# A change to a kernel

A Trainium2 kernel in raw Bass. Each change is traced through the code before it is run; then its result is given, and at the end why.

## The inputs

From the reference program:

~~~python
kernel_name = 'mk_adaln_ffn_d1_seqx_r2_2e9d1d'
~~~

The reference program's inputs, by name, type and shape:

~~~text
x: float32 [8, 512, 2048]
itok_B_0_23: int32 [8]
L0_cond_W: float32 [2048, 2048]
L0_cond_b: float32 [2048]
L0_cond_lora_As: float32 [32, 2048, 16]
L0_cond_lora_Bs: float32 [32, 16, 2048]
L0_ffn_route_w: float32 [8, 2048]
L0_ffn_A: float32 [8, 16, 2048]
L0_ffn_Bw: float32 [8, 2048, 16]
~~~

## The kernel

This version passes the check below.

~~~python
from contextlib import ExitStack
import concourse.bass as bass
from concourse import mybir
ALU = mybir.AluOpType
ACT = mybir.ActivationFunctionType
AX_X = mybir.AxisListType.X
F32 = mybir.dt.float32
F32R = mybir.dt.float32r
I32 = mybir.dt.int32
P = 128
GROUP = 32
NGROUPS = P // GROUP
def adaln_ffn(nc, xT, slot_of, head, W, PT, bias, loraA, loraB, BwT, outT):
    NPIECES, _, PIECE = xT.shape
    NWB, NWH, _, WO, WI = W.shape
    NB = slot_of.shape[1]
    C = NWH * WO
    NP2 = C // 2
    NQ = NPIECES // NB
    PC = C // NQ
    T = PIECE // PC
    E = 8
    R = 16
    ER = E * R
    PN = ER + E
    SCALING = 32 / R
    NSLOTS = loraA.shape[0]
    BIAS_ROW = E + R
    STACK = 3 * GROUP
    HALF = P // 2
    TURNS = HALF // E
    XN = E + PN
    JUDGES = HALF + GROUP
    XRING = 12
    WRING = 8
    SRING = 4
    NWP = NWB * NWH
    NHEAD = head.shape[0]
    HO = WO // NHEAD
    HEAD_W = HO * WI
    PT_PARTS = [(4, 8), (8, 12), (12, 16)]
    NPT = len(PT_PARTS)
    PT_AFTER = {3: 0, 6: 1, 9: 2}
    OPEN = NWB // 2
    ORDER = [(blk, part) for part in range(NWH) for blk in range(OPEN)] + [
        (blk, part) for blk in range(OPEN, NWB) for part in range(NWH)]
    DONE = [max(n for n in range(NWP) if ORDER[n][0] == blk) + 1 for blk in range(NWB)]
    assert ER == P and WI == 2 * P and NWB == NP2 and NB * R == P and BIAS_ROW < GROUP
    ctx = ExitStack()
    with ctx:
        def sb(name, shape, dt=F32, scope=ctx):
            return scope.enter_context(nc.sbuf_tensor(name, shape, dt))
        def psum(name, shape):
            return ctx.enter_context(nc.psum_tensor(name, shape, F32))
        def sem(name):
            return ctx.enter_context(nc.semaphore(name))
        phase1 = ExitStack()
        w_ring = sb("w_ring", [P, WRING, WO, WI], F32, phase1)
        phase1.close()
        x_hi = sb("x_hi", [P, SRING, 2, T], F32R)
        x_lo = sb("x_lo", [P, SRING, 2, T], F32R)
        assert WRING == 2 * SRING and WO * WI == 2 * T
        x_ring = sb("x_ring", [P, XRING, PIECE])
        lb = x_ring[:, 8, :].rearrange("p (b c r) -> p b c r", b=NB, c=C)
        bw_raw = x_ring[:, 9, :]
        lb_cols = x_ring[:, 11, :].rearrange("p (c b r) -> p c b r", b=NB, c=C)
        EARLY = (8, 9, 11)
        phase1 = ExitStack()
        pt = sb("pt", [P, C - WO, PN], F32, phase1)
        head_sb = sb("head_sb", [P, NHEAD, HEAD_W + HO * PN], F32, phase1)
        g_a = sb("g_a", [GROUP, NB, XN], F32, phase1)
        pb = sb("pb", [1, XN], F32, phase1)
        warm = sb("warm", [P, P], mybir.dt.bfloat16, phase1)
        beats0 = sb("beats0", [P, 2, E], F32, phase1)
        phase1.close()
        e_top = sb("e_top", [2 * GROUP, T])
        e_two = sb("e_two", [2 * GROUP, T])
        e_odd = sb("e_odd", [GROUP, T])
        e_sum = sb("e_sum", [GROUP, T])
        wh_hi = [sb(f"wh_hi{i}", [P, T], F32R) for i in range(2)]
        wh_lo = [sb(f"wh_lo{i}", [P, T], F32R) for i in range(2)]
        wh = sb("wh", [P, T])
        assert C * PN + HO * NHEAD * WI + NB * XN + XN + 2 * E + P // 2 <= 9 * T, "the second lot covers the first"
        bp = sb("bp", [P, XN])
        ones = sb("ones", [P, P])
        pb_sum = [sb(f"pb_sum{i}", [P, PN]) for i in range(2)]
        bias_sb = sb("bias_sb", [P, C])
        e_bias = sb("e_bias", [2 * GROUP, 1])
        slots = sb("slots", [1, NB], I32)
        m_hi = sb("m_hi", [P, C, ER], F32R)
        m_lo = sb("m_lo", [P, C, ER], F32R)
        ext = [sb(f"ext{i}", [P, C, GROUP]) for i in range(2)]
        la = sb("la", [P, NB, C, R])
        bw_hi = sb("bw_hi", [P, C * P], F32R)
        bw_lo = sb("bw_lo", [P, C * P], F32R)
        g_st = sb("g_st", [STACK, NB, 2, ER], F32R)
        def upper(ap):
            return ap[:, :, 0:E].unsqueeze(2).broadcast_to([ap.shape[0], ap.shape[1], TURNS, E])
        def lower(ap):
            view = upper(ap[:, :, 1:1 + E])
            return bass.AP(view.tensor, view.offset, [view.ap[0], view.ap[1], [1, TURNS], view.ap[3]])
        def turns(ap):
            return ap.rearrange("p b (k e) -> p b k e", e=E)
        G_PARTS = ((g_a[:, :, XN - ER:XN], lambda st: st[:, :, 0, :]),
                   (upper(g_a[:, :, :]), lambda st: turns(st[:, :, 1, 0:HALF])),
                   (lower(g_a[:, :, :]), lambda st: turns(st[:, :, 1, HALF:ER])))
        beats = sb("beats", [P, ER], F32R)
        sb("space", [P, HALF])
        e_st = sb("e_st", [STACK, T], F32R)
        ahead = sb("ahead", [P, T], F32R)
        bank_e = psum("bank_e", [P, T])
        bank_h = psum("bank_h", [P, T])
        bank_r = psum("bank_r", [P, T])
        bank_l = psum("bank_l", [P, T])
        bank_out = [psum(f"bank_out{i}", [P, 2, T]) for i in range(2)]
        d_slots, d_bias, d_bw, d_lb, d_la0, d_la = (sem(n) for n in ("d_slots", "d_bias", "d_bw", "d_lb", "d_la0", "d_la"))
        d_pt = [sem(f"d_pt{i}") for i in range(NPT)]
        d_head = [sem(f"d_head{h}") for h in range(NHEAD)]
        d_w_half = sem("d_w_half")
        d_w = [sem(f"d_w{i}") for i in range(WRING)]
        d_x = [sem(f"d_x{i}") for i in range(XRING)]
        d_out = [sem(f"d_out{i}") for i in range(XRING)]
        d_last = sem("d_last")
        d_g = sem("d_g")
        g_zero, g_const, g_lb, g_ext = sem("g_zero"), sem("g_const"), sem("g_lb"), sem("g_ext")
        t_pb, t_bp, t_w = (sem(n) for n in ("t_pb", "t_bp", "t_w"))
        t_ext, t_main, t_log, t_stack, t_count, t_out = (
            sem(n) for n in ("t_ext", "t_main", "t_log", "t_stack", "t_count", "t_out"))
        a_beats, a_bp, a_ghi, a_bw, a_m = (sem(n) for n in ("a_beats", "a_bp", "a_ghi", "a_bw", "a_m"))
        a_xhi, a_top, a_odd, a_ehi, a_log, a_wh = (sem(n) for n in ("a_xhi", "a_top", "a_odd", "a_ehi", "a_log", "a_wh"))
        v_warm, v_pb, v_glo, v_bw, v_m, v_xlo, v_two, v_sum, v_elo, v_ahead, v_w, v_wh, v_whlo, v_out = (
            sem(n) for n in ("v_warm", "v_pb", "v_glo", "v_bw", "v_m", "v_xlo", "v_two", "v_sum", "v_elo", "v_ahead", "v_w", "v_wh", "v_whlo", "v_out"))
        UNITS = [(b, 0, T) for b in range(NB - 1)] + [(NB - 1, t, T // 2) for t in (0, T // 2)]
        NU = len(UNITS)
        HELD = [2] * (NU - 1) + [3]
        def pt_chunk(c):
            if c >= WO:
                return pt[:, c - WO, :]
            at = HEAD_W + c % HO * PN
            return head_sb[:, c // HO, at:at + PN]
        def w_chunk(n, o, i):
            if n > 0:
                return w_ring[:, n % WRING, o, i * P:(i + 1) * P]
            at = o % HO * WI + i * P
            return head_sb[:, o // HO, at:at + P]
        def loads_in_slot(n):
            return n // WRING + (1 if n % WRING else 0)
        def leads(u):
            return UNITS[u][1] == 0
        def short(u):
            return UNITS[u][2] < T
        def x_landed(eng, k):
            eng.wait_ge(d_x[k % XRING], 16 * (k // XRING + 1))
        def x_piece(u, j):
            b, t0, nt = UNITS[u]
            return NQ * b + (C * t0 + 2 * nt * j) // PIECE
        def x_pair(u, j):
            nt = UNITS[u][2]
            at = 2 * nt * j % PIECE
            return x_ring[:, x_piece(u, j) % XRING, at:at + 2 * nt].rearrange("p (c t) -> p c t", c=2)
        def x_pieces(b, c):
            nt = UNITS[b][2]
            return [(C * t0 + nt * c) // PIECE + NQ * b for t0 in range(0, T, nt)]
        def x_chunk(b, c):
            if UNITS[b][2] == T:
                return x_pair(b, c // 2)[:, c % 2, :]
            first, parts = NQ * b % XRING, T // UNITS[b][2]
            whole = x_ring[:, first:first + NQ, :].rearrange("p (f q) (c t) -> p f (q c) t", f=parts, t=UNITS[b][2])
            return whole[:, :, c, :]
        WARM_UP = 8
        LB_AT = 6
        BW_AT = 19
        BP_AT = 20
        EHI_AT, ELO_AT = 1, 1
        LOG_AT, COPY_AT, AHEAD_AT, COUNT_AT, W_AT = 3, 4, 5, 6, 7
        ZEROED = 5
        CONSTS = 1 + 2 + 1 + 2 * (E - 1) + E
        def w_banks(blk):
            if blk == 2:
                return [(bank_e, 4, 1), (bank_h, 5, 1)]
            if blk == 3:
                return [(bank_r, 6, 1), (bank_l, 7, 1)]
            return [(bank_out[blk % 2], 2 * blk, 2)]
        M_LOTS = [sum(len(w_banks(b)) for b in range(blk + 1)) for blk in range(NWB)]
        def out_banks(u, j):
            nt = UNITS[u][2]
            if nt == T:
                return bank_out[j % 2][:, :, :]
            return bank_out[j // 2 % 2][:, j % 2, :].rearrange("p (i t) -> p i t", i=2)
        def last_banks(i):
            return bank_h[:, 0:UNITS[-1][2]] if i == 1 else out_banks(NU - 1, NP2 - 1)[:, 0, :]
        def pairs_added(u, j):
            if UNITS[u][2] == T:
                return NP2 * u + j - 1
            if UNITS[u - 1][2] == T and j < 4:
                return NP2 * u - 1 + j // 2
            return NP2 * u + j - 3
        def store_single(eng, i):
            u, j = NU - 1, NP2 - 1
            nt = UNITS[u][2]
            at = 2 * nt * j % PIECE + i * nt
            k = x_piece(u, j)
            eng.wait_ge(v_out, NP2 * NU - 1 + i + 1)
            eng.dma_start(outT[k, :, at:at + nt], x_ring[:, k % XRING, at:at + nt]).then_inc(d_last, 16)
        def store_pair(eng, u, j):
            nt = UNITS[u][2]
            at = 2 * nt * j % PIECE
            k = x_piece(u, j)
            eng.wait_ge(v_out, NP2 * u + j + 1)
            eng.dma_start(outT[k, :, at:at + 2 * nt], x_ring[:, k % XRING, at:at + 2 * nt]).then_inc(d_last, 16)
        block = ctx.enter_context(nc.Block())
        @block.sync
        def _(sp):
            def load_w(n):
                if n > WRING:
                    sp.wait_ge(t_w, n - WRING + 1)
                blk, part = ORDER[n]
                if n == 0:
                    for h in range(NHEAD):
                        sp.dma_start(head_sb[:, h, :], head[h]).then_inc(d_head[h], 16)
                elif n == 1:
                    sp.dma_start(w_ring[:, n, 0:WO // 2, :], W[blk, part, :, 0:WO // 2, :]).then_inc(d_w_half, 16)
                    sp.dma_start(w_ring[:, n, WO // 2:WO, :], W[blk, part, :, WO // 2:WO, :]).then_inc(d_w[n], 16)
                else:
                    sp.dma_start(w_ring[:, n % WRING, :, :], W[blk, part]).then_inc(d_w[n % WRING], 16)
            def load_x(k):
                slot = k % XRING
                if k >= XRING:
                    sp.wait_ge(d_out[slot], 16 * (k // XRING))
                elif slot in EARLY:
                    sp.wait_ge(t_bp, 1)
                    sp.wait_ge(v_bw, 1)
                sp.dma_start(x_ring[:, slot, :], xT[k]).then_inc(d_x[slot], 16)
            def store(k):
                sp.wait_ge(v_out, (k + 1) * (PC // 2))
                sp.dma_start(outT[k], x_ring[:, k % XRING, :]).then_inc(d_out[k % XRING], 16)
            for n in range(NWP):
                load_w(n)
                if n in PT_AFTER:
                    k = PT_AFTER[n]
                    c0, c1 = PT_PARTS[k]
                    sp.dma_start(pt[:, c0 - WO:c1 - WO, :], PT[:, c0:c1, :]).then_inc(d_pt[k], 16)
                if n == 7:
                    sp.dma_start(bias_sb[:, :], bias).then_inc(d_bias, 16)
                if n == BW_AT:
                    sp.dma_start(bw_raw, BwT).then_inc(d_bw, 16)
                if n >= NWP - 4 * NQ and n % 4 == 3:
                    load_x((n - NWP + 4 * NQ) // 4)
            for k in range(NQ, XRING):
                load_x(k)
            LAG = 2
            LAST = NPIECES - NQ
            for k in range(LAST):
                store(k)
                if k >= LAG and k - LAG + XRING < NPIECES:
                    load_x(k - LAG + XRING)
            for u in range(NB - 1, NU):
                for j in range(NP2):
                    if u < NU - 1 or j % 2 == 0:
                        store_pair(sp, u, j)
            store_single(sp, 1)
            for s in range(XRING):
                sp.wait_ge(d_out[s], 16 * len(range(s, LAST, XRING)))
            sp.wait_ge(d_last, 16 * (NP2 * (NU - NB + 1) + 1))
        @block.gpsimd
        def _(pool):
            zeroed = (e_bias[:, :], g_a[:, :, :], ext[0][:, :, :], ext[1][:, :, :])
            for t in zeroed:
                pool.memset(t, 0.0).then_inc(g_zero, 1)
            pool.memset(ones[:, :], 1.0).then_inc(g_const, 1)
            pool.memset(beats0[:, :, :], 0.0).then_inc(g_zero, 1)
            pool.wait_ge(g_zero, ZEROED)
            def select(ap, keep, value, base, pattern, channel=1):
                pool.affine_select(out=ap, in_=ap, compare_op=keep, fill=value, base=base,
                                   pattern=pattern, channel_multiplier=channel).then_inc(g_const, 1)
            select(e_bias[:, :], ALU.not_equal, 1.0, -BIAS_ROW, [[0, 1]])
            for twice in range(2):
                select(g_a[:, :, twice * E:(twice + 1) * E], ALU.not_equal, 1.0, 0, [[0, NB], [-1, E]])
            for k in range(TURNS - 1):
                n = k + 1
                if k >= 1:
                    pool.wait_ge(g_const, 4 + 2 * k)
                select(beats0[:, :, E - n:E], ALU.not_equal, 1.0, -(TURNS * k + E - n), [[0, 2], [-1, n]])
                pool.wait_ge(g_const, 4 + 2 * k + 1)
                select(beats0[:, :, 0:n], ALU.not_equal, -1.0, -(TURNS * k + E - n), [[0, 2], [-1, n]])
            for e in range(E):
                pool.wait_ge(g_const, 4 + 2 * (E - 1) + e)
                select(beats0[:, :, e:e + 1], ALU.not_equal, 0.5 - e, -HALF, [[0, 2], [0, 1]])
            pool.wait_ge(d_lb, 16 * NB)
            pool.tensor_copy(lb_cols, lb.rearrange("p b c r -> p c b r")).then_inc(g_lb, 1)
            def load_ext(b):
                if b == 2:
                    pool.wait_ge(d_la, 16 * (NB - 2))
                if b >= 2:
                    pool.wait_ge(t_ext, b - 1)
                pool.tensor_copy(ext[b % 2][:, :, E:E + R], la[:, b, :, :]).then_inc(g_ext, 1)
            pool.wait_ge(d_la0, 16 * 2)
            for b in range(NB):
                load_ext(b)
        @block.scalar
        def _(act):
            act.dma_start(slots[:, :], slot_of).then_inc(d_slots, 16)
            act.wait_ge(d_slots, 16)
            slot = [act.value_load(slots[0:1, b:b + 1], min_val=0, max_val=NSLOTS - 1) for b in range(NB)]
            def load_a(b0, b1):
                for b in range(b0, b1):
                    act.dma_start(la[:, b, :, :].rearrange("p c r -> p (c r)"),
                                  loraA[bass.ds(slot[b], 1), :, :].rearrange("s p n -> p (s n)")).then_inc(
                                      d_la0 if b < 2 else d_la, 16)
            def copy(out, in_, done):
                act.activation(out, in_, ACT.Copy).then_inc(done, 1)
            def m_block(n):
                act.wait_ge(t_w, DONE[n])
                for bank, c, k in w_banks(n):
                    sums = bank[:, :, 0:PN] if k == 2 else bank[:, 0:PN].unsqueeze(1)
                    copy(m_hi[:, c:c + k, :], sums[:, :, E:PN], a_m)
                    for i in range(2):
                        copy(ext[i][:, c:c + k, 0:E], sums[:, :, 0:E], a_m)
            def split_hi(u, j):
                b, _, nt = UNITS[u]
                g = NP2 * u + j
                if u == 0 and j < SRING:
                    act.wait_ge(t_w, NWP - WRING + j + 1)
                elif g >= SRING:
                    act.wait_ge(t_main, g - SRING + 1)
                x_landed(act, x_piece(u, j))
                copy(x_hi[:, g % SRING, :, 0:nt], x_pair(u, j), a_xhi)
            act.wait_ge(g_zero, ZEROED)
            for n in range(NWB):
                if n == 0:
                    act.wait_ge(t_w, LB_AT)
                    for b in range(NB):
                        act.dma_start(lb[:, b, :, :].rearrange("p c r -> p (c r)"),
                                      loraB[bass.ds(slot[b], 1), :, :].rearrange("s p n -> p (s n)")).then_inc(d_lb, 16)
                    load_a(0, 2)
                if n == BP_AT // NWH:
                    act.wait_ge(t_bp, 1)
                    act.activation(bp[:, E:XN], bank_l[:, 0:PN], ACT.Copy, scale=float(SCALING)).then_inc(a_bp, 1)
                    act.activation(bp[:, 0:E], bank_l[:, 0:E], ACT.Copy, scale=float(SCALING)).then_inc(a_bp, 1)
                    act.wait_ge(t_pb, 1)
                    copy(pb[:, E:XN], bank_r[0:1, 0:PN], a_bp)
                    copy(pb[:, 0:E], bank_r[0:1, 0:E], a_bp)
                    act.wait_ge(a_bp, 4)
                    act.wait_ge(g_const, 4)
                    for b in range(NB):
                        act.dma_start(g_a[E:E + R, b, :], bp[b * R:(b + 1) * R, :]).then_inc(d_g, 16)
                    act.dma_start(g_a[BIAS_ROW:BIAS_ROW + 1, :, :], pb[:, :].unsqueeze(1).broadcast_to([1, NB, XN])).then_inc(d_g, 16)
                    load_a(2, NB)
                if n == NWB - 2:
                    act.wait_ge(d_g, 16 * (NB + 1))
                    for part, form in G_PARTS:
                        for i in range(2):
                            copy(form(g_st[i * GROUP:(i + 1) * GROUP, :, :, :]), part, a_ghi)
                    act.wait_ge(g_const, CONSTS)
                    judge, verdict = beats0[:, :, :].rearrange("p b e -> p (b e)").unsqueeze(1), beats[:, :].unsqueeze(1)
                    copy(turns(verdict[:, :, 0:HALF]), upper(judge), a_beats)
                    copy(turns(verdict[:, :, HALF:ER]), lower(judge), a_beats)
                    copy(ahead[HALF:JUDGES, :], ones[HALF:JUDGES, 0:1].broadcast_to([GROUP, T]), a_beats)
                if n == NWB - 3:
                    act.wait_ge(d_bw, 16)
                    copy(bw_hi[:, :], bw_raw, a_bw)
                if n == NWB - 1:
                    for j in range(SRING):
                        split_hi(0, j)
                m_block(n)
            for u, (b, t0, nt) in enumerate(UNITS):
                if leads(u):
                    act.wait_ge(t_ext, b + 1)
                    if b >= 1:
                        act.wait_ge(v_two, b)
                    act.activation(e_top[:, :], bank_e[2 * GROUP:4 * GROUP, :], ACT.Identity,
                                   bias=e_bias[:, 0:1]).then_inc(a_top, 1)
                for j in range(NP2):
                    if j < 2 and short(u):
                        split_hi(u, SRING + j)
                    if j == 0 and leads(u):
                        act.wait_ge(v_two, b + 1)
                        if b >= 1:
                            act.wait_ge(v_sum, b)
                        copy(e_odd[:, :], e_two[GROUP:2 * GROUP, :], a_odd)
                    if j == EHI_AT and leads(u):
                        act.wait_ge(v_sum, b + 1)
                        if b >= 1:
                            act.wait_ge(t_stack, b)
                        copy(e_st[0:GROUP, :], e_sum[:, :], a_ehi)
                        copy(e_st[2 * GROUP:3 * GROUP, :], e_sum[:, :], a_ehi)
                    if j == COPY_AT and leads(u):
                        act.wait_ge(t_log, b + 1)
                        if b >= 1:
                            act.wait_ge(v_whlo, b)
                        copy(wh[:, :], bank_l[:, :], a_log)
                    if j < SRING:
                        if j >= 2 or not short(u):
                            split_hi(u, SRING + j)
                    elif u + 1 < NU:
                        split_hi(u + 1, j - SRING)
                act.wait_ge(v_wh, u + 1)
                if u >= 2:
                    act.wait_ge(t_out, NP2 * (u - 1))
                copy(wh_hi[u % 2][:, 0:nt], wh[:, t0:t0 + nt], a_wh)
            for j in range(1, NP2 - 1, 2):
                store_pair(act, NU - 1, j)
            store_single(act, 0)
        @block.vector
        def _(dve):
            def sub(out, a, b, done):
                dve.tensor_tensor(out, a, b, ALU.subtract).then_inc(done, 1)
            def m_block(n):
                for i, (bank, c, k) in enumerate(w_banks(n)):
                    sums = bank[:, :, 0:PN] if k == 2 else bank[:, 0:PN].unsqueeze(1)
                    dve.wait_ge(a_m, 3 * (M_LOTS[n] - len(w_banks(n)) + i + 1))
                    sub(m_lo[:, c:c + k, :], sums[:, :, E:PN], m_hi[:, c:c + k, :], v_m)
            def split_lo(u, j):
                nt = UNITS[u][2]
                g = NP2 * u + j
                if u == 0 and j < SRING:
                    dve.wait_ge(t_w, NWP - SRING + j + 1)
                elif g >= SRING:
                    dve.wait_ge(t_main, g - SRING + 1)
                dve.wait_ge(a_xhi, g + 1)
                sub(x_lo[:, g % SRING, :, 0:nt], x_pair(u, j), x_hi[:, g % SRING, :, 0:nt], v_xlo)
            dve.memset(warm[:, :], 0.0).then_inc(v_warm, 1)
            dve.wait_ge(d_bias, 16)
            for c in range(C):
                if c < WO and c % HO == 0:
                    dve.wait_ge(d_head[c // HO], 16)
                for k in range(NPT):
                    if c == PT_PARTS[k][0]:
                        dve.wait_ge(d_pt[k], 16)
                if c == 0:
                    dve.tensor_scalar(pb_sum[0][:, :], pt_chunk(0), bias_sb[:, 0:1], None, ALU.mult).then_inc(v_pb, 1)
                else:
                    dve.wait_ge(v_pb, c)
                    dve.scalar_tensor_tensor(out=pb_sum[c % 2][:, :], in0=pt_chunk(c), scalar=bias_sb[:, c:c + 1],
                                             in1=pb_sum[(c - 1) % 2][:, :], op0=ALU.mult, op1=ALU.add).then_inc(v_pb, 1)
            for n in range(NWB):
                if n == NWB - 2:
                    for k, (part, form) in enumerate(G_PARTS):
                        dve.wait_ge(a_ghi, 2 * k + 1)
                        sub(form(g_st[2 * GROUP:3 * GROUP, :, :, :]), part, form(g_st[0:GROUP, :, :, :]), v_glo)
                if n == NWB - 3:
                    dve.wait_ge(a_bw, 1)
                    sub(bw_lo[:, :], bw_raw, bw_hi[:, :], v_bw)
                if n == NWB - 1:
                    for j in range(SRING - 1):
                        split_lo(0, j)
                m_block(n)
            def sum_two(b):
                dve.wait_ge(a_top, b + 1)
                if b >= 1:
                    dve.wait_ge(a_odd, b)
                dve.tensor_tensor(e_two[:, :], bank_e[0:2 * GROUP, :], e_top[:, :], ALU.add).then_inc(v_two, 1)
            def sum_all(b):
                dve.wait_ge(a_odd, b + 1)
                if b >= 1:
                    dve.wait_ge(a_ehi, 2 * b)
                dve.tensor_tensor(e_sum[:, :], e_two[0:GROUP, :], e_odd[:, :], ALU.add).then_inc(v_sum, 1)
            def split_e(b):
                dve.wait_ge(a_ehi, 2 * b + 1)
                if b >= 1:
                    dve.wait_ge(t_stack, b)
                sub(e_st[GROUP:2 * GROUP, :], e_sum[:, :], e_st[0:GROUP, :], v_elo)
            def compare(b):
                dve.wait_ge(a_log, b + 1)
                if b >= 1:
                    dve.wait_ge(t_count, b)
                dve.tensor_tensor(ahead[0:HALF, :], wh[0:HALF, :], bank_l[HALF:P, :], ALU.is_gt).then_inc(v_ahead, 1)
            def weight(b):
                dve.wait_ge(t_count, b + 1)
                dve.scalar_tensor_tensor(out=wh[:, :], in0=bank_r[:, :], scalar=0.0, in1=wh[:, :],
                                         op0=ALU.is_ge, op1=ALU.mult).then_inc(v_w, 1)
            def weigh(u):
                b, t0, nt = UNITS[u]
                dve.wait_ge(t_main, NP2 * (u + 1))
                dve.wait_ge(v_w, b + 1)
                dve.tensor_tensor(wh[:, t0:t0 + nt], bank_h[:, 0:nt], wh[:, t0:t0 + nt], ALU.mult).then_inc(v_wh, 1)
            def weigh_lo(u):
                _, t0, nt = UNITS[u]
                dve.wait_ge(a_wh, u + 1)
                if u >= 2:
                    dve.wait_ge(t_out, NP2 * (u - 1))
                sub(wh_lo[u % 2][:, 0:nt], wh[:, t0:t0 + nt], wh_hi[u % 2][:, 0:nt], v_whlo)
            def add_x(u, j):
                x = x_pair(u, j)
                dve.wait_ge(t_out, NP2 * u + j + 1)
                dve.tensor_tensor(x, out_banks(u, j), x, ALU.add).then_inc(v_out, 1)
            dve.wait_ge(g_const, CONSTS)
            split_lo(0, SRING - 1)
            for u, (b, _, _) in enumerate(UNITS):
                for j in range(NP2):
                    if j == 0 and leads(u):
                        sum_two(b)
                    if j < 2 and short(u):
                        split_lo(u, SRING + j)
                    if j == 0 and leads(u):
                        sum_all(b)
                    if j == ELO_AT and leads(u):
                        split_e(b)
                    if j == (AHEAD_AT if u >= 1 else COPY_AT) and leads(u):
                        compare(b)
                    if j == W_AT and leads(u):
                        weight(b)
                        if u == 0:
                            weigh(u)
                    if j < SRING:
                        if j >= 2 or not short(u):
                            split_lo(u, SRING + j)
                    elif u + 1 < NU:
                        split_lo(u + 1, j - SRING)
                    if u >= 1 and 1 <= j <= NP2 - HELD[u]:
                        add_x(u - 1, j - 1)
                if u >= 1:
                    weigh(u)
                    add_x(u - 1, NP2 - HELD[u])
                weigh_lo(u)
                if u >= 1:
                    for j in range(NP2 - HELD[u] + 1, NP2):
                        add_x(u - 1, j)
            for j in range(NP2 - 1):
                add_x(NU - 1, j)
            for i in range(2):
                x = x_pair(NU - 1, NP2 - 1)[:, i, :]
                dve.wait_ge(t_out, NP2 * NU - 1 + i + 1)
                dve.tensor_tensor(x, last_banks(i), x, ALU.add).then_inc(v_out, 1)
        @block.tensor
        def _(pe):
            mm = pe.matmul
            def w_piece(n):
                blk, part = ORDER[n]
                if part == 0 and blk >= OPEN:
                    pe.wait_ge(v_m, M_LOTS[blk - OPEN if blk < OPEN + 2 else blk - 2])
                cuts = {0: range(0, WO + 1, HO), 1: (0, WO // 2, WO)}.get(n, (0, WO))
                for o0, o1 in zip(cuts, cuts[1:]):
                    if n == 0:
                        pe.wait_ge(d_head[o0 // HO], 16)
                    elif o1 < WO:
                        pe.wait_ge(d_w_half, 16)
                    else:
                        pe.wait_ge(d_w[n % WRING], 16 * loads_in_slot(n))
                    for i in range(2):
                        bank = w_banks(blk)[i][0][:, 0:PN] if len(w_banks(blk)) == 2 else w_banks(blk)[0][0][:, i, 0:PN]
                        for o in range(o0, o1):
                            k = part * WO + o
                            for p in range(NPT):
                                if blk == 0 and i == 0 and k == PT_PARTS[p][0]:
                                    pe.wait_ge(d_pt[p], 16)
                            last = mm(bank, w_chunk(n, o, i), pt_chunk(k), start=(k == 0), stop=(k == C - 1))
                last.then_inc(t_w, 1)
            pe.wait_ge(v_warm, 1)
            for _ in range(WARM_UP):
                mm(bank_h[:, :], warm[:, :], warm[:, :].unsqueeze(1).broadcast_to([P, T // P, P]), start=True, stop=True)
            for n in range(BP_AT):
                w_piece(n)
            pe.wait_ge(g_lb, 1)
            pe.wait_ge(v_m, M_LOTS[OPEN - 1])
            for c in range(C):
                last = mm(bank_l[:, 0:PN], lb_cols[:, c, :, :].rearrange("p b r -> p (b r)"), pt_chunk(c),
                          start=(c == 0), stop=(c == C - 1))
            last.then_inc(t_bp, 1)
            pe.wait_ge(v_pb, C)
            pe.wait_ge(g_const, CONSTS)
            mm(bank_r[:, 0:PN], ones[:, :], pb_sum[(C - 1) % 2][:, :], start=True, stop=True).then_inc(t_pb, 1)
            for n in range(BP_AT, NWP):
                w_piece(n)
            def out_pair(u, j):
                nt = UNITS[u][2]
                if u == 0 and j < 2:
                    pe.wait_ge(v_m, M_LOTS[-1])
                else:
                    pe.wait_ge(v_out, pairs_added(u, j))
                if u == 0 and j == 0:
                    pe.wait_ge(v_bw, 1)
                if j == 0:
                    pe.wait_ge(v_whlo, u + 1)
                hi, lo = wh_hi[u % 2][:, 0:nt], wh_lo[u % 2][:, 0:nt]
                for i in range(2):
                    o = slice((2 * j + i) * P, (2 * j + i + 1) * P)
                    out = last_banks(i) if (u, j) == (NU - 1, NP2 - 1) else out_banks(u, j)[:, i, :]
                    mm(out, bw_hi[:, o], hi, start=True, stop=False)
                    mm(out, bw_hi[:, o], lo, start=False, stop=False)
                    last = mm(out, bw_lo[:, o], hi, start=False, stop=True)
                    if i == 1 or (u == NU - 1 and j == NP2 - 1):
                        last.then_inc(t_out, 1)
            pe.wait_ge(v_glo, 3)
            pe.wait_ge(a_ghi, 6)
            pe.wait_ge(a_beats, 3)
            for u, (b, t0, nt) in enumerate(UNITS):
                if leads(u):
                    pe.wait_ge(g_ext, b + 1)
                    if b >= 1:
                        pe.wait_ge(a_top, b)
                        pe.wait_ge(v_two, b)
                    for r in range(C // NGROUPS):
                        for g in range(NGROUPS):
                            c = r * NGROUPS + g
                            for k in x_pieces(b, c):
                                if c == 0 or k not in x_pieces(b, c - 1):
                                    x_landed(pe, k)
                            if u == 0 and c % 2 == 0:
                                pe.wait_ge(a_m, 3 * M_LOTS[c // 2])
                            last = mm(bank_e[g * GROUP:(g + 1) * GROUP, :], ext[b % 2][:, c, :], x_chunk(b, c),
                                      start=(r == 0), stop=(r == C // NGROUPS - 1))
                    last.then_inc(t_ext, 1)
                if u >= 1:
                    pe.wait_ge(v_wh, u)
                else:
                    pe.wait_ge(v_m, M_LOTS[-1])
                h = bank_h[:, 0:nt]
                for j in range(NP2):
                    g = NP2 * u + j
                    pe.wait_ge(v_xlo, g + 1)
                    for i in range(2):
                        c = 2 * j + i
                        hi, lo = x_hi[:, g % SRING, i, 0:nt], x_lo[:, g % SRING, i, 0:nt]
                        mm(h, m_hi[:, c, :], hi, start=(c == 0), stop=False)
                        mm(h, m_hi[:, c, :], lo, start=False, stop=False)
                        last = mm(h, m_lo[:, c, :], hi, start=False, stop=(c == C - 1))
                    last.then_inc(t_main, 1)
                    if j == LOG_AT and leads(u):
                        pe.wait_ge(a_ehi, 2 * (b + 1))
                        pe.wait_ge(v_elo, b + 1)
                        if b >= 1:
                            pe.wait_ge(a_log, b)
                            pe.wait_ge(v_ahead, b)
                        mm(bank_l[:, :], g_st[:, b, 1, :], e_st[:, :], start=True, stop=True).then_inc(t_log, 1)
                    if j == LOG_AT:
                        mm(h, g_st[:, b, 0, :], e_st[:, t0:t0 + nt], start=False, stop=False).then_inc(t_stack, 1)
                    if u >= 1 and 1 <= j <= NP2 - HELD[u]:
                        out_pair(u - 1, j - 1)
                    if j == COUNT_AT and leads(u):
                        pe.wait_ge(v_ahead, b + 1)
                        if b >= 1:
                            pe.wait_ge(v_w, b)
                        mm(bank_r[:, :], beats[0:JUDGES, :], ahead[0:JUDGES, :], start=True, stop=True).then_inc(t_count, 1)
                if u >= 1:
                    for j in range(NP2 - HELD[u], NP2):
                        out_pair(u - 1, j)
            for j in range(NP2):
                out_pair(NU - 1, j)
def kernel(x, itok_B_0_23, L0_cond_W, L0_cond_b, L0_cond_lora_As, L0_cond_lora_Bs, L0_ffn_route_w, L0_ffn_A, L0_ffn_Bw):
    import numpy as np
    import concourse.bacc as bacc
    from concourse.bass_utils import run_bass_kernel_spmd
    x, slot_of, W, bias, loraA, loraB, route_w, A, Bw = (np.asarray(a) for a in (
        x, itok_B_0_23, L0_cond_W, L0_cond_b, L0_cond_lora_As, L0_cond_lora_Bs, L0_ffn_route_w, L0_ffn_A, L0_ffn_Bw))
    nb, t, d = x.shape
    dout, din = W.shape
    nslots, _, r = loraA.shape
    e = route_w.shape[0]
    c, pc, wblock, wo = d // P, 4, 2 * P, 4
    def pieces(a):
        whole = a[:-1].reshape(-1, P, pc * t)
        halves = a[-1].reshape(c // pc // 2, 2, P, pc, 2, t // 2).transpose(4, 0, 2, 1, 3, 5)
        return np.concatenate([whole, halves.reshape(-1, P, pc * t)])
    def unpieced(a):
        whole = a[:-(c // pc)].reshape(nb - 1, c // pc, P, pc, t)
        halves = a[-(c // pc):].reshape(2, c // pc // 2, P, 2, pc, t // 2).transpose(1, 3, 2, 4, 0, 5)
        return np.concatenate([whole, halves.reshape(1, c // pc, P, pc, t)])
    half = P // 2
    turned = np.array([(i // half, i % half // e, i % e) for i in range(P)])
    rows = np.where(turned[:, 0] == 1, turned[:, 2] + turned[:, 1] + 1, turned[:, 2]) % e * r + half // e * turned[:, 0] + turned[:, 1]
    weights = W.reshape(dout // (wo * P), wo, P, din // wblock, wblock).transpose(3, 0, 2, 1, 4)
    factors = np.concatenate([route_w, A.reshape(e * r, dout)[rows]]).reshape(e * r + e, dout // P, P).transpose(2, 1, 0)
    head = np.concatenate([
        a.reshape(P, 2, -1).transpose(1, 0, 2) for a in (weights[0, 0], factors[:, :wo])], axis=2)
    arrays = {
        "xT": pieces(x.reshape(nb, t, c // pc, pc, P).transpose(0, 2, 4, 3, 1)),
        "slot_of": slot_of.reshape(1, nb),
        "head": head,
        "W": weights,
        "PT": factors,
        "bias": bias.reshape(dout // P, P).T,
        "loraA": loraA.reshape(nslots, c, P, r).transpose(0, 2, 1, 3).reshape(nslots, P, c * r),
        "loraB": loraB.reshape(nslots, r, dout // P, P).transpose(0, 3, 2, 1).reshape(nslots, P, dout // P * r),
        "BwT": Bw.transpose(0, 2, 1).reshape(e * r, dout)[rows],
    }
    arrays = {name: np.ascontiguousarray(a) for name, a in arrays.items()}
    nc = bacc.Bacc("TRN2", target_bir_lowering=False, num_devices=1)
    ins = [nc.dram_tensor(name, a.shape, mybir.dt.from_np(a.dtype), kind="ExternalInput").ap() for name, a in arrays.items()]
    outT = nc.dram_tensor("outT", arrays["xT"].shape, F32, kind="ExternalOutput").ap()
    adaln_ffn(nc, *ins, outT)
    got = run_bass_kernel_spmd(nc, [arrays], core_ids=[0]).results[0]["outT"]
    return np.ascontiguousarray(unpieced(got).transpose(0, 4, 1, 3, 2).reshape(nb, t, d))
~~~

## The check

Each version is built for the chip and then run in the instruction-level simulator with its race detector on. The run must end, and the outputs must be finite and agree with the reference within bounds. A version can fail by a data race, a semaphore race, a deadlock, NaN or inf, wrong values, a read of memory that it has not written, or a refusal by the build. The simulator fills memory that was never written with NaN and refuses most reads of bytes that still belong to an earlier tile.

## Change 1, to the kernel above

~~~diff
--- before.py
+++ after.py
@@ -30,7 +30,6 @@
     HALF = P // 2
     TURNS = HALF // E
     XN = E + PN
-    JUDGES = HALF + GROUP
     XRING = 12
     WRING = 8
     SRING = 4
@@ -93,7 +92,7 @@
         la = sb("la", [P, NB, C, R])
         bw_hi = sb("bw_hi", [P, C * P], F32R)
         bw_lo = sb("bw_lo", [P, C * P], F32R)
-        g_st = sb("g_st", [STACK, NB, 2, ER], F32R)
+        g_st = sb("g_st", [P, NB, 2, ER], F32R)
         def upper(ap):
             return ap[:, :, 0:E].unsqueeze(2).broadcast_to([ap.shape[0], ap.shape[1], TURNS, E])
         def lower(ap):
@@ -106,7 +105,7 @@
                    (lower(g_a[:, :, :]), lambda st: turns(st[:, :, 1, HALF:ER])))
         beats = sb("beats", [P, ER], F32R)
         sb("space", [P, HALF])
-        e_st = sb("e_st", [STACK, T], F32R)
+        e_st = sb("e_st", [P, T], F32R)
         ahead = sb("ahead", [P, T], F32R)
         bank_e = psum("bank_e", [P, T])
         bank_h = psum("bank_h", [P, T])
@@ -122,7 +121,7 @@
         d_out = [sem(f"d_out{i}") for i in range(XRING)]
         d_last = sem("d_last")
         d_g = sem("d_g")
-        g_zero, g_const, g_lb, g_ext = sem("g_zero"), sem("g_const"), sem("g_lb"), sem("g_ext")
+        g_zero, g_const, g_rest, g_lb, g_ext = sem("g_zero"), sem("g_const"), sem("g_rest"), sem("g_lb"), sem("g_ext")
         t_pb, t_bp, t_w = (sem(n) for n in ("t_pb", "t_bp", "t_w"))
         t_ext, t_main, t_log, t_stack, t_count, t_out = (
             sem(n) for n in ("t_ext", "t_main", "t_log", "t_stack", "t_count", "t_out"))
@@ -286,6 +285,11 @@
             for e in range(E):
                 pool.wait_ge(g_const, 4 + 2 * (E - 1) + e)
                 select(beats0[:, :, e:e + 1], ALU.not_equal, 0.5 - e, -HALF, [[0, 2], [0, 1]])
+            pool.wait_ge(g_const, CONSTS)
+            pool.memset(g_st[STACK:P, :, :, :].bitcast(F32), 0.0).then_inc(g_rest, 1)
+            pool.wait_ge(g_rest, 1)
+            pool.memset(e_st[STACK:P, :].bitcast(F32), 0.0).then_inc(g_rest, 1)
+            pool.wait_ge(g_rest, 2)
             pool.wait_ge(d_lb, 16 * NB)
             pool.tensor_copy(lb_cols, lb.rearrange("p b c r -> p c b r")).then_inc(g_lb, 1)
             def load_ext(b):
@@ -355,7 +359,7 @@
                     judge, verdict = beats0[:, :, :].rearrange("p b e -> p (b e)").unsqueeze(1), beats[:, :].unsqueeze(1)
                     copy(turns(verdict[:, :, 0:HALF]), upper(judge), a_beats)
                     copy(turns(verdict[:, :, HALF:ER]), lower(judge), a_beats)
-                    copy(ahead[HALF:JUDGES, :], ones[HALF:JUDGES, 0:1].broadcast_to([GROUP, T]), a_beats)
+                    copy(ahead[HALF:P, :], ones[HALF:P, 0:1].broadcast_to([P - HALF, T]), a_beats)
                 if n == NWB - 3:
                     act.wait_ge(d_bw, 16)
                     copy(bw_hi[:, :], bw_raw, a_bw)
@@ -584,6 +588,7 @@
             pe.wait_ge(v_glo, 3)
             pe.wait_ge(a_ghi, 6)
             pe.wait_ge(a_beats, 3)
+            pe.wait_ge(g_rest, 2)
             for u, (b, t0, nt) in enumerate(UNITS):
                 if leads(u):
                     pe.wait_ge(g_ext, b + 1)
@@ -631,7 +636,7 @@
                         pe.wait_ge(v_ahead, b + 1)
                         if b >= 1:
                             pe.wait_ge(v_w, b)
-                        mm(bank_r[:, :], beats[0:JUDGES, :], ahead[0:JUDGES, :], start=True, stop=True).then_inc(t_count, 1)
+                        mm(bank_r[:, :], beats[:, :], ahead[:, :], start=True, stop=True).then_inc(t_count, 1)
                 if u >= 1:
                     for j in range(NP2 - HELD[u], NP2):
                         out_pair(u - 1, j)
~~~

### Trace

1. The diff, hunk by hunk.
- `JUDGES` is removed.
- `g_st` grows from 96 to 128 partitions.
- `e_st` grows from 96 to 128 partitions.
- Semaphore `g_rest` is added.
- GpSimd gains a wait on `g_const`, two memsets of partitions 96..127 of `g_st` and `e_st` through `.bitcast(F32)`, and waits on `g_rest`.
- The ScalarE copy of ones into `ahead` covers partitions 64..127 instead of 64..95.
- TensorE gains `pe.wait_ge(g_rest, 2)`.
- The count matmul into `bank_r` contracts over 128 partitions of `beats` and `ahead`.
- The unchanged matmuls on `g_st[:, b, 1, :]`, `g_st[:, b, 0, :]` and `e_st[:, ...]` now read 128 partitions.

2. Numbers. `NB * R == P` gives NB = 8. `wo = 4`, `WI = 256`, and `WO * WI == 2 * T` gives T = 512. `PT_PARTS` ends at 16, so C = 16. STACK = 96, HALF = 64, TURNS = 8, CONSTS = 1 + 2 + 1 + 14 + 8 = 26. `JUDGES` had two uses, both rewritten.

3. Space and aliasing. The free bytes per partition stay: `g_st` 8 × 2 × 128 × 4 = 8192, `e_st` 2048. An allocation reserves its bytes on all 128 partitions, so no address moves. Do the new partitions lie over first-lot tensors still in use? First lot in floats: `pt` 12 × 136 = 1632, `head_sb` 2 × (512 + 272) = 1568, `g_a` 8 × 144 = 1152, `pb` 144, `warm` 64, `beats0` 16, total 4576. The second lot, `e_top` to `wh`, is 9 × 512 = 4608. `g_st` and `e_st` are allocated after `wh`, `bp`, `m_hi` and the rest, clear of both closed scopes; the assert on `9 * T` holds this for the second scope.

4. Can `pool.wait_ge(g_const, CONSTS)` be met? Increments of `g_const`: memset of `ones` 1; select on `e_bias` 2; two on `g_a` 4; the loop k = 0..6 adds two each, reaching 6 at k = 0, 12 at k = 3, 18 at k = 6; the e loop adds 8, reaching 26. All come from GpSimd instructions ahead of the wait, so it is met and equals the final value.

5. `g_rest`. First memset gives 1, `pool.wait_ge(g_rest, 1)`, second memset gives 2, `pool.wait_ge(g_rest, 2)`. Could value 1 be met by either increment? The second memset is issued only after the wait at 1, so the first alone meets it. TensorE waits for 2, the total. There is no cycle: the memsets depend only on GpSimd's own constants, and they stand before `pool.wait_ge(d_lb, 16 * NB)`, so `g_lb`, which TensorE needs earlier, is only slightly delayed.

6. Neighbours on GpSimd. Before: the last select on `beats0`, complete by the wait at 26. After: the copy into `lb_cols`, behind the wait at 2. The memsets touch different tensors from both, and waits separate all of them.

7. Ordering of the memset bytes. Other writers of `g_st`: ScalarE on partitions 0..31 and 32..63, VectorE on 64..95. Other writers of `e_st`: ScalarE on 0..31 and 64..95, VectorE on 32..63. None touches 96..127, so no write overlaps. The readers are `mm(bank_l[:, :], g_st[:, b, 1, :], e_st[:, :], ...)` and `mm(h, g_st[:, b, 0, :], e_st[:, t0:t0 + nt], ...)`, inside the unit loop, after `pe.wait_ge(g_rest, 2)`. The memsets cover all 8 × 2 × 128 and all 512 columns. At u = 0, u = 4 and u = 8 (t0 = 256, nt = 256) the extra 32 rows add 0 × 0, and nothing rewrites them.

8. The wider `ahead` write. `ones` is set on all partitions and ScalarE stands behind `act.wait_ge(g_const, CONSTS)`. The access starts at partition 64 and spans 64, with broadcast shape [64, 512] matching the output. `a_beats` still gets three increments, matching `pe.wait_ge(a_beats, 3)`. `compare` writes `ahead[0:HALF, :]` only, disjoint from it.

9. The wider count matmul. Are `beats` rows 96..127 written? `verdict` is `beats[:, :]`, copied on all 128 partitions from `beats0`, which is zeroed on all 128. Are those rows zero? Each select fills where base + partition + pattern equals 0. Loop k: partition = 8k + 8 − n + index with n = k + 1; k = 0 gives 7; k = 6 gives 49 + (0..6) = 49..55. The e loop has base −64, filling partition 64 only. Rows 65..127 remain 0.0, so ones × 0 adds nothing and `bank_r` is unchanged in value.

10. Legality of the new writers. GpSimd writes SBUF only, at partition 96, 32 partitions, four-byte elements, which is sound for that engine. The dtype is the open point. `g_st` and `e_st` are declared `F32R` and feed matmuls as float32r. Every other writer of an `F32R` tensor in the kernel (`x_hi`, `x_lo`, `wh_hi`, `wh_lo`, `m_hi`, `m_lo`, `bw_hi`, `bw_lo`, `beats`, `ahead`, `g_st`, `e_st`) has a float32r output on ScalarE or VectorE; even constants take that route, with `beats0` and `ones` built as F32 on GpSimd and then copied into `beats` and `ahead`. The hi/lo split `sub(x_lo, x, x_hi)` only makes sense if a float32r output rounds. The Trainium skill, "DMA: Bandwidth & Descriptors", states that a float32r destination always counts as a cast, so the format is treated as distinct from float32 on the write side.

11. Following that point. The two memsets write with output dtype float32 into bytes that a matmul then reads as float32r, a producer and consumer pairing that appears nowhere in the original kernel. Does the build accept an unrounded float32 producer for a float32r matmul operand? The Trainium skill does not say. Numerically 0.0 is exact in either reading. The printed lines show that the kernel avoids such a producer everywhere at the cost of extra copies, and that this change is the first to introduce one, on two tensors read by two matmuls. No line rounds those rows afterwards. The suspicion stays open, and it would be met at build time on every schedule.

12. Weighing. The new semaphore is unambiguous (step 5), the new reads are written and ordered (steps 7 to 9), no space or alias changes (step 3), and values are unchanged. No race, deadlock, NaN or unwritten read follows from the diff. The only unresolved item is the float32-typed memset into float32r matmul operands. If the build accepts it, the run should pass, with the riskiest read, `g_st` and `e_st` rows 96..127, closed by `pe.wait_ge(g_rest, 2)`. If the build checks the producer's dtype, the refusal comes before anything runs. The consistent use of float32r writers elsewhere suggests such a check exists, so the forecast leans to a refusal by the build, with a pass as the close alternative.

Verdict before the run: the build refuses it (chance of passing: 45 in 100).

### Result

The version passed the check. It also gave the right result on a Trainium2 chip.

## Why change 1 passed

A near version failed with a data race:

~~~text
RaceCondition: Serialization hazard (Pool instruction with Q7 core 6 writing SBUF partitions 96-111 then Pool instruction with Q7 core 0 writing SBUF partitions 96-111): the earlier instruction is Pool instruction #10 and engine Pool is only synchronized with Pool instructions through #4 when the current instruction issues; two Q7 cores both reading, or both writing, the same 16 SBUF partitions at the same time can corrupt data and hang the Pool engine (seen on trn2 hardware). Make the Pool engine wait for the earlier instruction's completion before it issues the current one.
Earlier instruction:
[cut]
~~~

From that version to this one:

~~~diff
--- before.py
+++ after.py
@@ -122,5 +122,5 @@
         d_last = sem("d_last")
         d_g = sem("d_g")
-        g_zero, g_const, g_lb, g_ext = sem("g_zero"), sem("g_const"), sem("g_lb"), sem("g_ext")
+        g_zero, g_const, g_rest, g_lb, g_ext = sem("g_zero"), sem("g_const"), sem("g_rest"), sem("g_lb"), sem("g_ext")
         t_pb, t_bp, t_w = (sem(n) for n in ("t_pb", "t_bp", "t_w"))
         t_ext, t_main, t_log, t_stack, t_count, t_out = (
@@ -173,5 +173,5 @@
         EHI_AT, ELO_AT = 1, 1
         LOG_AT, COPY_AT, AHEAD_AT, COUNT_AT, W_AT = 3, 4, 5, 6, 7
-        ZEROED = 7
+        ZEROED = 5
         CONSTS = 1 + 2 + 1 + 2 * (E - 1) + E
         def w_banks(blk):
@@ -265,11 +265,8 @@
         def _(pool):
             zeroed = (e_bias[:, :], g_a[:, :, :], ext[0][:, :, :], ext[1][:, :, :])
-            unused = (g_st[STACK:P, :, :, :], e_st[STACK:P, :])
             for t in zeroed:
                 pool.memset(t, 0.0).then_inc(g_zero, 1)
             pool.memset(ones[:, :], 1.0).then_inc(g_const, 1)
             pool.memset(beats0[:, :, :], 0.0).then_inc(g_zero, 1)
-            for t in unused:
-                pool.memset(t.bitcast(F32), 0.0).then_inc(g_zero, 1)
             pool.wait_ge(g_zero, ZEROED)
             def select(ap, keep, value, base, pattern, channel=1):
@@ -289,4 +286,9 @@
                 pool.wait_ge(g_const, 4 + 2 * (E - 1) + e)
                 select(beats0[:, :, e:e + 1], ALU.not_equal, 0.5 - e, -HALF, [[0, 2], [0, 1]])
+            pool.wait_ge(g_const, CONSTS)
+            pool.memset(g_st[STACK:P, :, :, :].bitcast(F32), 0.0).then_inc(g_rest, 1)
+            pool.wait_ge(g_rest, 1)
+            pool.memset(e_st[STACK:P, :].bitcast(F32), 0.0).then_inc(g_rest, 1)
+            pool.wait_ge(g_rest, 2)
             pool.wait_ge(d_lb, 16 * NB)
             pool.tensor_copy(lb_cols, lb.rearrange("p b c r -> p c b r")).then_inc(g_lb, 1)
@@ -587,5 +589,5 @@
             pe.wait_ge(a_ghi, 6)
             pe.wait_ge(a_beats, 3)
-            pe.wait_ge(g_zero, ZEROED)
+            pe.wait_ge(g_rest, 2)
             for u, (b, t0, nt) in enumerate(UNITS):
                 if leads(u):
~~~

The change is most fragile at the two new GpSimd memsets on `g_st[STACK:P, ...]` and `e_st[STACK:P, :]`. They start at partition 96, and Q7 cores are counted from the operand's start partition, so core 0 writes 96-111. In an instruction that starts at partition 0, core 6 writes those partitions. The hazard goes by partitions, not tensors; that rule comes from the message.

The near version issued both memsets straight after the memsets of `ones` and `beats0`, with no wait. The message reports core 6 and then core 0 writing 96-111. Only the two new memsets start at partition 96, so the later instruction is one of them and the earlier is one of the 128-partition memsets ahead of it; the cut message does not name them.

In this version `pool.wait_ge(g_const, CONSTS)` closes that hazard. The count 1 + 1 + 2 + 14 + 8 = 26 covers `ones` and every select, and the `g_zero` memsets completed at `pool.wait_ge(g_zero, ZEROED)`. After the memsets, `pool.wait_ge(g_rest, 2)` keeps them clear of the 128-partition copy into `lb_cols`; dropping it was not run. The unwaited memsets at the top all start at partition 0, so each partition keeps its core.

`pe.wait_ge(g_rest, 2)` orders the matmul reads. The added rows contribute zero: both stacks are zero there, and `beats0` is filled only in partitions 7 to 55 and 64. The build accepted the `.bitcast(F32)` memsets, and the chip gave the right result.

The trace in hindsight. Steps 11 and 12 went wrong. Step 12 says the float32r writers elsewhere suggest "such a check exists", and the trace forecast a refusal on that alone. No printed line shows such a check. The Trainium skill, "DMA: Bandwidth & Descriptors", calls a float32r destination a cast only for DMAs, and step 10 stretched that to a compute memset. The hi/lo split explains the rounding writers of the split tensors, though not those of `beats` and `ahead`, and step 11 itself noted that 0.0 is exact in either reading. With steps 3 to 9 closed, the forecast should have been a pass.

Step 6 cited the right waits but leaned on "touch different tensors", which gives no protection against the Q7 hazard. It never noted that a start at partition 96 shifts the cores. Step 12 therefore named the matmul read as riskiest instead of the memsets. The counts in steps 3, 4 and 9 recount correctly: 4576 against 4608, 26, and 49..55.

To carry over. When a change adds a GpSimd write whose operand starts at a nonzero partition, check that completion waits separate it from neighbouring GpSimd writes to the same partitions, even in other tensors. Do not infer a build refusal of a memset from a coding habit of other writers when no printed line or skill page states the rule.
